# GRU scan keeps its recurrent state in transposed layout; gate activations are transposed instead, and the output add is split in two

A Trainium2 kernel in raw Bass, reviewed for correctness before it was run.

## The reference

~~~python
import numpy as np
import jax
import jax.numpy as jnp
def _softmax(x, axis=-1):
    return jax.nn.softmax(x, axis=axis)
def _gelu(x):
    return jax.nn.gelu(x, approximate=True)
def _silu(x):
    return jax.nn.silu(x)
def _sigmoid(x):
    return jax.nn.sigmoid(x)
def _layernorm(x, axis=-1, eps=1e-05):
    m = jnp.mean(x, axis=axis, keepdims=True)
    v = jnp.var(x, axis=axis, keepdims=True)
    return (x - m) / jnp.sqrt(v + eps)
def _scatter_add(tgt, idx, src, axis=0):
    return tgt.at[idx].add(src)
def _segment_sum(src, seg, n):
    return jax.ops.segment_sum(src, seg, n)
kernel_name = 'mk_cond_resid_d2_seqx_r4_f08289'
def setup_inputs(seed: int=0):
    np.random.seed(seed)
    _w = jnp.asarray
    def _rec_inputs():
        import jax
        import jax.numpy as jnp
        _rk = jax.random.key(seed)
        x = -0.0002928 + 1 * jax.random.normal(jax.random.fold_in(_rk, 1), (8, 512, 256), jnp.float32)
        _lenS = 512 - jax.random.randint(jax.random.fold_in(_rk, 7), (8,), 0, max(1, 512 // 4) + 1, jnp.int32)
        _lenS2 = 512 - jax.random.randint(jax.random.fold_in(_rk, 8), (8,), 0, max(1, 512 // 4) + 1, jnp.int32)
        cond_1024 = 0.0061147 + 1.02565 * jax.random.normal(jax.random.fold_in(_rk, 11), (8, 256), jnp.float32)
        return (x, cond_1024)
    x, cond_1024 = _rec_inputs()
    def _L0_cond_setup():
        import jax, jax.numpy as jnp
        import numpy as np
        D, HS, HE, E, K = (256, 512, 256, 8, 2)
        B, T = (4, 256)
        N_SHARED = 1
        key = jax.random.key(seed)
        ks = jax.random.split(key, 9)
        g = lambda k, shape, s: jax.random.normal(k, shape, jnp.float32) * s
        return {'x': g(ks[0], (B, T, D), 1.0), 't_emb': g(ks[1], (B, D), 1.0), 'router_W': g(ks[2], (2 * D, E), 0.01), 'router_bias': jnp.zeros((E,), jnp.float32), 'w1': g(ks[3], (D, HS), 0.02), 'w3': g(ks[4], (D, HS), 0.02), 'w2': g(ks[5], (HS, D), 0.02), 'W1e': g(ks[6], (E, D, HE), 0.02), 'W2e': g(ks[7], (E, HE, D), 0.02)}
    _L0_cond_all = _L0_cond_setup()
    _L0_cond_in = {k: v for k, v in _L0_cond_all.items() if k in ('router_W', 'router_bias', 'w1', 'w3', 'w2', 'W1e', 'W2e')}
    del _L0_cond_all
    def _L1_cond_setup():
        import jax, jax.numpy as jnp
        import numpy as np
        B, T, C = (64, 128, 256)
        key = jax.random.key(seed)
        ks = jax.random.split(key, 17)
        s_in = 1.0 / np.sqrt(C)
        def lin(kw, kb, fan_in):
            s = 1.0 / np.sqrt(fan_in)
            W = jax.random.uniform(kw, (C, fan_in), jnp.float32, -s, s)
            b = jax.random.uniform(kb, (C,), jnp.float32, -s, s)
            return (W, b)
        Wxz, bxz = lin(ks[0], ks[1], C)
        Whz, bhz = lin(ks[2], ks[3], C)
        Wxr, bxr = lin(ks[4], ks[5], C)
        Whr, bhr = lin(ks[6], ks[7], C)
        Wxh, bxh = lin(ks[8], ks[9], C)
        Whh, bhh = lin(ks[10], ks[11], C)
        Whq, bhq = lin(ks[12], ks[13], C)
        X = jax.random.normal(ks[14], (B, T, C), jnp.float32)
        h0 = jax.random.normal(ks[15], (B, C), jnp.float32)
        return {'X': X, 'h0': h0, 'Wxz': Wxz, 'bxz': bxz, 'Whz': Whz, 'bhz': bhz, 'Wxr': Wxr, 'bxr': bxr, 'Whr': Whr, 'bhr': bhr, 'Wxh': Wxh, 'bxh': bxh, 'Whh': Whh, 'bhh': bhh, 'Whq': Whq, 'bhq': bhq}
    _L1_cond_all = _L1_cond_setup()
    _L1_cond_in = {k: v for k, v in _L1_cond_all.items() if k in ('Wxz', 'bxz', 'Whz', 'bhz', 'Wxr', 'bxr', 'Whr', 'bhr', 'Wxh', 'bxh', 'Whh', 'bhh', 'Whq', 'bhq')}
    del _L1_cond_all
    return {'x': x, 'cond_1024': cond_1024, 'L0_cond_router_W': _L0_cond_in['router_W'], 'L0_cond_router_bias': _L0_cond_in['router_bias'], 'L0_cond_w1': _L0_cond_in['w1'], 'L0_cond_w3': _L0_cond_in['w3'], 'L0_cond_w2': _L0_cond_in['w2'], 'L0_cond_W1e': _L0_cond_in['W1e'], 'L0_cond_W2e': _L0_cond_in['W2e'], 'L1_cond_Wxz': _L1_cond_in['Wxz'], 'L1_cond_bxz': _L1_cond_in['bxz'], 'L1_cond_Whz': _L1_cond_in['Whz'], 'L1_cond_bhz': _L1_cond_in['bhz'], 'L1_cond_Wxr': _L1_cond_in['Wxr'], 'L1_cond_bxr': _L1_cond_in['bxr'], 'L1_cond_Whr': _L1_cond_in['Whr'], 'L1_cond_bhr': _L1_cond_in['bhr'], 'L1_cond_Wxh': _L1_cond_in['Wxh'], 'L1_cond_bxh': _L1_cond_in['bxh'], 'L1_cond_Whh': _L1_cond_in['Whh'], 'L1_cond_bhh': _L1_cond_in['bhh'], 'L1_cond_Whq': _L1_cond_in['Whq'], 'L1_cond_bhq': _L1_cond_in['bhq']}
def reference(x, cond_1024, L0_cond_router_W, L0_cond_router_bias, L0_cond_w1, L0_cond_w3, L0_cond_w2, L0_cond_W1e, L0_cond_W2e, L1_cond_Wxz, L1_cond_bxz, L1_cond_Whz, L1_cond_bhz, L1_cond_Wxr, L1_cond_bxr, L1_cond_Whr, L1_cond_bhr, L1_cond_Wxh, L1_cond_bxh, L1_cond_Whh, L1_cond_bhh, L1_cond_Whq, L1_cond_bhq):
    import jax
    import jax.numpy as jnp
    def _L0_cond_ref(x, t_emb, router_W, router_bias, w1, w3, w2, W1e, W2e):
        import jax, jax.numpy as jnp
        import numpy as np
        D, HS, HE, E, K = (256, 512, 256, 8, 2)
        B, T = (4, 256)
        N_SHARED = 1
        Bb, Tt, C = x.shape
        xf = x.reshape(-1, C)
        tf = jnp.broadcast_to(t_emb[:, None, :], (Bb, Tt, C)).reshape(-1, C)
        N = xf.shape[0]
        shared = jax.nn.silu(xf @ w1) * (xf @ w3) @ w2
        s = jax.nn.sigmoid((jnp.concatenate([xf, tf], axis=-1) @ router_W).astype(jnp.float32))
        sel_scores = s + router_bias
        _, topk_idx = jax.lax.top_k(sel_scores, K)
        s_sel = jnp.take_along_axis(s, topk_idx, axis=1)
        denom = s_sel.sum(axis=1, keepdims=True)
        gates = jnp.where(denom > 1e-09, s_sel / (denom + 1e-09), 1.0 / K).astype(x.dtype)
        combine = jnp.zeros((N, E), x.dtype).at[jnp.arange(N)[:, None], topk_idx].add(gates)
        h = jax.nn.gelu(jnp.einsum('nc,ech->enh', xf, W1e), approximate=False)
        y = jnp.einsum('enh,ehc->enc', h, W2e)
        routed = jnp.einsum('ne,enc->nc', combine, y)
        return ((shared + routed) / (N_SHARED + K)).reshape(Bb, Tt, C)
    def _L1_cond_ref(X, h0, Wxz, bxz, Whz, bhz, Wxr, bxr, Whr, bhr, Wxh, bxh, Whh, bhh, Whq, bhq):
        import jax, jax.numpy as jnp
        import numpy as np
        B, T, C = (64, 128, 256)
        Xz = jnp.einsum('btc,hc->tbh', X, Wxz) + bxz
        Xr = jnp.einsum('btc,hc->tbh', X, Wxr) + bxr
        Xh = jnp.einsum('btc,hc->tbh', X, Wxh) + bxh
        def step(H, xs):
            xz, xr, xh = xs
            Z = jax.nn.sigmoid(xz + H @ Whz.T + bhz)
            R = jax.nn.sigmoid(xr + H @ Whr.T + bhr)
            H_tilda = jnp.tanh(xh + R * H @ Whh.T + bhh)
            H_new = Z * H + (1.0 - Z) * H_tilda
            Y = H_new @ Whq.T + bhq
            return (H_new, Y)
        _, Ys = jax.lax.scan(step, h0, (Xz, Xr, Xh))
        return jnp.transpose(Ys, (1, 0, 2))
    x = x + _L0_cond_ref(x, cond_1024, L0_cond_router_W, L0_cond_router_bias, L0_cond_w1, L0_cond_w3, L0_cond_w2, L0_cond_W1e, L0_cond_W2e)
    x = x + _L1_cond_ref(x, cond_1024, L1_cond_Wxz, L1_cond_bxz, L1_cond_Whz, L1_cond_bhz, L1_cond_Wxr, L1_cond_bxr, L1_cond_Whr, L1_cond_bhr, L1_cond_Wxh, L1_cond_bxh, L1_cond_Whh, L1_cond_bhh, L1_cond_Whq, L1_cond_bhq)
    return x
_drawn_inputs = setup_inputs
def setup_inputs(seed=0):
    import zlib
    import numpy as np
    out = dict(_drawn_inputs(seed))
    spreads = {'L0_cond_router_bias': (0.0, 0.554)}
    factors = {'cond_1024': 2.983,
     'L0_cond_router_W': 8.0,
     'L0_cond_w1': 7.149,
     'L0_cond_w3': 7.03,
     'L0_cond_w2': 7.05,
     'L0_cond_W1e': 4.449,
     'L0_cond_W2e': 4.341,
     'L1_cond_bxz': 47.982,
     'L1_cond_Whz': 4.074,
     'L1_cond_bhz': 52.178,
     'L1_cond_Wxr': 40.356,
     'L1_cond_bxr': 64.0,
     'L1_cond_Whr': 64.0,
     'L1_cond_bhr': 64.0,
     'L1_cond_bxh': 20.631,
     'L1_cond_bhh': 21.956,
     'L1_cond_Whh': 3.397,
     'L1_cond_bhq': 5.762}
    for name, (base, spread) in spreads.items():
        noise = np.random.default_rng([zlib.crc32(name.encode()), seed]).standard_normal(out[name].shape)
        drawn = base * np.exp(spread * noise) if base else spread * noise
        out[name] = jnp.asarray(drawn.astype(out[name].dtype))
    for name, factor in factors.items():
        out[name] = (out[name] * factor).astype(out[name].dtype)
    return out
~~~

## The kernel before

This version passed the check below.

~~~python
import concourse.bass as bass
from concourse import mybir
from contextlib import ExitStack
def moe_then_gru(nc, x, cond, router_w, router_b, w1, w3, w2, we1, we2,
                 wxz, bxz, whz, bhz, wxr, bxr, whr, bhr, wxh, bxh, whh, bhh, whq, bhq, out):
    F32 = mybir.dt.float32
    ALU = mybir.AluOpType
    ACT = mybir.ActivationFunctionType
    AX = mybir.AxisListType
    B, T, C = x.shape
    P = 128
    TS = P // B
    NT = T // TS
    KC = C // P
    HS = w1.shape[1]
    NE = we1.shape[0]
    HE = we1.shape[2]
    NSH = HS // P
    NUP = NSH + NE
    NDN = 1 + NE
    NG = 4
    GW = C // NG
    Q = 32
    NI = GW // Q
    GATES = 3
    RW = GATES * GW
    TOP_K = 2
    HALF = TS // 2
    ctx = ExitStack()
    with ctx:
        def sb(name, shape):
            return ctx.enter_context(nc.sbuf_tensor(name, shape, F32))
        def sem(name):
            return ctx.enter_context(nc.semaphore(name))
        x_all = sb("x_all", [P, NT, C])
        xT_all = sb("xT_all", [P, NT, KC, P])
        cond_tok = sb("cond_tok", [P, C])
        condT = sb("condT", [P, KC, P])
        rw_sb = sb("rw_sb", [P, 2 * KC, NE])
        rbias = sb("rbias", [P, NE])
        w1_sb = sb("w1_sb", [P, KC, HS])
        w3_sb = sb("w3_sb", [P, KC, HS])
        w2_sb = sb("w2_sb", [P, NSH, C])
        we1_sb = sb("we1_sb", [P, NE, KC, HE])
        we2_sb = sb("we2_sb", [P, NE, HE // P, C])
        raw = [sb(f"raw{i}", [P, KC, C]) for i in range(7)]
        ordered = {r: sb(f"ordered{r}", [P, KC, C]) for r in (1, 3, 5, 6)}
        wxT = sb("wxT", [P, KC, NG, GATES, GW])
        whT = sb("whT", [P, GATES, NI, C])
        wqT = sb("wqT", [P, NI, C])
        bias_x = sb("bias_x", [P, NG, GATES, GW])
        bias_h = sb("bias_h", [P, NG, GATES, GW])
        bias_q = sb("bias_q", [P, C])
        ident = sb("ident", [P, P])
        zeros = sb("zeros", [P, P])
        rank = sb("rank", [P, NE])
        logits = sb("logits", [P, NT, NE])
        rbase = sb("rbase", [P, NE])
        score = sb("score", [P, NT, NE])
        sel = sb("sel", [P, NT, NE])
        hit = sb("hit", [P, NT, NE])
        first = sb("first", [P, NT, NE])
        mask = sb("mask", [P, NT, NE])
        gates_all = sb("gates_all", [P, NT, NE])
        best = sb("best", [P, NT])
        den = sb("den", [P, NT])
        rden = sb("rden", [P, NT])
        okay = sb("okay", [P, NT])
        xT_cur = sb("xT_cur", [P, KC, P])
        x_cur = sb("x_cur", [P, C])
        gates_cur = sb("gates_cur", [P, NE])
        sig = sb("sig", [P, NSH, P])
        hid = sb("hid", [P, NUP, 2 * P])
        acc = sb("acc", [P, C])
        x1_cur = sb("x1_cur", [P, C])
        x1T = sb("x1T", [P, KC, P])
        xproj = sb("xproj", [P, NG, RW])
        xs = sb("xs", [P, TS, RW])
        state = sb("state", [P, 2, NI, Q])
        h0_rows = sb("h0_rows", [P, NI, Q])
        t_r = sb("t_r", [P, NI, Q])
        t_z = sb("t_z", [P, NI, Q])
        t_h = sb("t_h", [P, NI, Q])
        rh = sb("rh", [P, NI, Q])
        rhT = sb("rhT", [P, NI, Q])
        zs = sb("zs", [P, NI, Q])
        cand = sb("cand", [P, NI, Q])
        hist = sb("hist", [P, TS, NI, Q])
        yst = sb("yst", [P, NI, P])
        x_res = sb("x_res", [P, C])
        y_bias = sb("y_bias", [P, C])
        y_out = sb("y_out", [P, C])
        bank = [ctx.enter_context(nc.psum_tensor(f"bank{i}", [P, 512], F32)) for i in range(8)]
        r_ps, zc_ps = bank[0], bank[1]
        up_ps = bank[2:5]
        dn_ps = bank[5:7]
        misc = bank[7]
        tr_ps = bank[2:6]
        by_token = nc.dram_tensor("gate_inputs_by_token", [P, NG, RW], F32, kind="Internal").ap()
        ld_x = sem("ld_x")
        ld_router = sem("ld_router")
        ld_gru = sem("ld_gru")
        ld_bias = sem("ld_bias")
        ld_w13 = sem("ld_w13")
        ld_w2 = sem("ld_w2")
        ld_we1 = sem("ld_we1")
        ld_we2 = sem("ld_we2")
        ident0 = sem("ident0")
        ident_ready = sem("ident_ready")
        consts_ready = sem("consts_ready")
        ordered_done = sem("ordered_done")
        tr_done = sem("tr_done")
        tr_act = sem("tr_act")
        tr_dve = sem("tr_dve")
        logits_done = sem("logits_done")
        logits_ready = sem("logits_ready")
        score_ready = sem("score_ready")
        gates_ready = sem("gates_ready")
        dve_setup = sem("dve_setup")
        bias_ready = sem("bias_ready")
        xT_loaded = sem("xT_loaded")
        xg_loaded = sem("xg_loaded")
        up_done = sem("up_done")
        sig_done = sem("sig_done")
        silu_done = sem("silu_done")
        shared_ready = sem("shared_ready")
        gelu_ready = sem("gelu_ready")
        dn_done = sem("dn_done")
        acc_done = sem("acc_done")
        x1_done = sem("x1_done")
        x1_stored = sem("x1_stored")
        x1T_done = sem("x1T_done")
        x1T_ready = sem("x1T_ready")
        xp_done = sem("xp_done")
        xp_ready = sem("xp_ready")
        xp_stored = sem("xp_stored")
        xs_first = sem("xs_first")
        xs_second = sem("xs_second")
        bits_set = sem("bits_set")
        seeded_r = sem("seeded_r")
        seeded_zc = sem("seeded_zc")
        hT_ready = sem("hT_ready")
        r_done = sem("r_done")
        z_done = sem("z_done")
        c_done = sem("c_done")
        tr_ready = sem("tr_ready")
        tz_ready = sem("tz_ready")
        th_ready = sem("th_ready")
        rh_done = sem("rh_done")
        rhT_ready = sem("rhT_ready")
        cand_done = sem("cand_done")
        state_done = sem("state_done")
        yst_ready = sem("yst_ready")
        y_done = sem("y_done")
        x_res_loaded = sem("x_res_loaded")
        y_bias_done = sem("y_bias_done")
        y_ready = sem("y_ready")
        out_stored = sem("out_stored")
        XG = NT * KC // 4
        WORDER = [(0, "x", 0), (2, "x", 1), (4, "x", 2), (1, "h", 0), (3, "h", 1), (5, "h", 2), (6, "q", 0)]
        WSCALE = {"x": [1.0, 1.0, 1.0], "h": [0.5, 0.5, 0.25], "q": [0.5]}
        WGROUPS = [(r, kind, gate, k) for r, kind, gate in WORDER for k in range(KC)]
        NTR = XG + 1 + len(WGROUPS)
        gru_w = [wxr, whr, wxz, whz, wxh, whh, whq]
        gate_bx = [bxr, bxz, bxh]
        gate_bh = [bhr, bhz, bhh]
        LDX, LDR, LDG = 16 * B, 16 * (2 + B), 16 * (7 + NG)
        LDB = 16 * (2 * GATES * 1 + 1)
        def evacuate(m):
            src = tr_ps[m % 4]
            if m < XG:
                n = 4 // KC
                return xT_all[:, m * n:(m + 1) * n, :, :].rearrange("p n k t -> p (n k t)"), src[:, 0:512], 1.0
            if m == XG:
                return condT[:, :, :].rearrange("p k t -> p (k t)"), src[:, 0:C], 1.0
            _, kind, gate, k = WGROUPS[m - XG - 1]
            s = WSCALE[kind][gate]
            if kind == "x":
                return wxT[:, k, :, gate, :], src[:, 0:C].rearrange("p (j n) -> p j n", j=NG), s
            if kind == "h":
                return whT[:, gate, k, :], src[:, 0:C], s
            return wqT[:, k, :], src[:, 0:C], s
        XP_STEP = 2
        Y_STEP = XP_STEP + KC * GATES
        UP_MM = 2 * KC
        UP_GAP1 = {0: range(0, 2), 1: range(7, 9)}
        UP_GAP2 = {0: range(2, 7), **{s: range(4 + 5 * s, min(9 + 5 * s, NUP * UP_MM)) for s in range(1, 9)}}
        ACT_GAP1 = {1: [0], 2: [2], 3: [3], 4: [4, 5], 5: [6], 6: [7], 7: [8], 8: [9, 10], 9: [11]}
        ACT_GAP2 = {1: [1]}
        SILU_GAP1 = {1: 0, 2: 2, 3: 3}
        SILU_GAP2 = {1: 1}
        DN_GAP1 = {10: [("shared", 2)], 11: [(0, 1)], 12: [(2, 0)], 13: [(3, 1)], 14: [(5, 0)], 15: [(6, 1)]}
        DN_GAP2 = {9: [("shared", 0), ("shared", 1)], 10: [("shared", 3), (0, 0)], 11: [(1, 0), (1, 1)],
                   12: [(2, 1), (3, 0)], 13: [(4, 0), (4, 1)], 14: [(5, 1), (6, 0)], 15: [(7, 0), (7, 1)]}
        ADD_GAP1 = {12: 2, 14: 5}
        ADD_GAP2 = {10: 0, 11: 1, 12: 3, 13: 4, 14: 6, 15: 7}
        def stages(n):
            return 0 <= n < NT, n + 2 < NT, 0 <= n + 1 < NT, 0 <= n - 1 < NT
        def iterations(eng, body):
            for n in (-2, -1, 0, 1):
                body(n, *stages(n), n + 3 < NT)
            with eng.Fori(2, NT - 3) as i:
                body(i, True, True, True, True, True)
            for n in range(NT - 3, NT + 1):
                body(n, *stages(n), n + 3 < NT)
        def above(n, least):
            return n >= least if isinstance(n, int) else True
        block = ctx.enter_context(nc.Block())
        @block.sync
        def _(sp):
            for b in range(B):
                sp.dma_start(x_all[b * TS:(b + 1) * TS, :, :],
                             x[b, :, :].rearrange("(n t) c -> t n c", t=TS)).then_inc(ld_x, 16)
            sp.dma_start(rw_sb[:, :, :], router_w.rearrange("(k p) e -> p k e", p=P)).then_inc(ld_router, 16)
            sp.dma_start(rbias[:, :], router_b.rearrange("(a e) -> a e", a=1).to_broadcast([P, NE])).then_inc(ld_router, 16)
            for b in range(B):
                sp.dma_start(cond_tok[b * TS:(b + 1) * TS, :],
                             cond[b:b + 1, :].to_broadcast([TS, C])).then_inc(ld_router, 16)
            for r in range(7):
                sp.dma_start(raw[r][:, :, :], gru_w[r].rearrange("(o p) c -> p o c", p=P)).then_inc(ld_gru, 16)
            sp.wait_ge(consts_ready, 1)
            for j in range(NG):
                sp.dma_start(h0_rows[Q * j:Q * j + B, :, :], cond[:, GW * j:GW * (j + 1)].rearrange("b (i q) -> b i q", i=NI)).then_inc(ld_gru, 16)
            sp.dma_start(w1_sb[:, :, :], w1.rearrange("(k p) h -> p k h", p=P)).then_inc(ld_w13, 16)
            sp.dma_start(w3_sb[:, :, :], w3.rearrange("(k p) h -> p k h", p=P)).then_inc(ld_w13, 16)
            sp.dma_start(we1_sb[:, :, :, :], we1.rearrange("e (k p) h -> p e k h", p=P)).then_inc(ld_we1, 16)
            sp.dma_start(w2_sb[:, :, :], w2.rearrange("(k p) c -> p k c", p=P)).then_inc(ld_w2, 16)
            sp.dma_start(we2_sb[:, :, :, :], we2.rearrange("e (k p) c -> p e k c", p=P)).then_inc(ld_we2, 16)
            for gate in range(GATES):
                for dst, src in ((bias_x, gate_bx[gate]), (bias_h, gate_bh[gate])):
                    sp.dma_start(dst[:, :, gate, :], src.rearrange("(a j n) -> a j n", a=1, j=NG)
                                 .to_broadcast([P, NG, GW])).then_inc(ld_bias, 16)
            sp.dma_start(bias_q[:, :], bhq.rearrange("(a c) -> a c", a=1).to_broadcast([P, C])).then_inc(ld_bias, 16)
            sp.wait_ge(tr_act, 1)
            sp.dma_start(xT_cur[:, :, :], xT_all[:, 0, :, :]).then_inc(xT_loaded, 16)
            def gate_rows(half, done):
                for j in range(NG):
                    src = by_token[:, j, :].rearrange("(b t) c -> b t c", b=B)[:, half * HALF:(half + 1) * HALF, :]
                    sp.dma_start(xs[Q * j:Q * j + B, half * HALF:(half + 1) * HALF, :], src).then_inc(done, 16)
            def body(n, scan, moe, proj, outs, more):
                if moe:
                    if above(n, -1):
                        sp.wait_ge(x1_done, n + 2)
                    sp.wait_ge(gates_ready, 1)
                    sp.dma_start(x_cur[:, :], x_all[:, bass.ds(n + 2, 1), :].rearrange("p a c -> p (a c)")).then_inc(xg_loaded, 16)
                    sp.dma_start(gates_cur[:, :], gates_all[:, bass.ds(n + 2, 1), :].rearrange("p a c -> p (a c)")).then_inc(xg_loaded, 16)
                if proj:
                    sp.wait_ge(x1_done, n + 2)
                    sp.dma_start(x_all[:, bass.ds(n + 1, 1), :].rearrange("p a c -> p (a c)"), x1_cur[:, :]).then_inc(x1_stored, 16)
                if outs:
                    if above(n, 2):
                        sp.wait_ge(y_ready, n - 1)
                    if not proj:
                        sp.wait_ge(x1_stored, 16 * n)
                    sp.dma_start(x_res[:, :], x_all[:, bass.ds(n - 1, 1), :].rearrange("p a c -> p (a c)")).then_inc(x_res_loaded, 16)
                if proj:
                    sp.wait_ge(xp_ready, GATES * (n + 2))
                    sp.dma_start(by_token, xproj[:, :, :]).then_inc(xp_stored, 16)
                    sp.wait_ge(xp_stored, 16 * (n + 2))
                    gate_rows(0, xs_first)
                if outs:
                    sp.wait_ge(y_ready, n)
                    sp.dma_start(out_tile(n - 1), y_out[:, :]).then_inc(out_stored, 16)
                if more:
                    sp.wait_ge(up_done, NUP * (n + 3))
                    sp.dma_start(xT_cur[:, :, :], xT_all[:, bass.ds(n + 3, 1), :, :].rearrange("p a k t -> p (a k) t")).then_inc(xT_loaded, 16)
                if proj:
                    if scan:
                        sp.wait_ge(seeded_zc, TS * (n + 1))
                    gate_rows(1, xs_second)
            def out_tile(n):
                return out[:, bass.ds(n * TS, TS), :]
            iterations(sp, body)
            sp.wait_ge(out_stored, 16 * NT)
        @block.gpsimd
        def _(pool):
            pool.memset(h0_rows[:, :, :], 0.0).then_inc(ident0, 1)
            pool.memset(ident[:, :], 0.0).then_inc(ident0, 1)
            pool.wait_ge(ident0, 2)
            pool.affine_select(out=ident[:, :], in_=ident[:, :], compare_op=ALU.not_equal, fill=1.0, base=0,
                               pattern=[[-1, P]], channel_multiplier=1).then_inc(ident_ready, 1)
            for e in range(NE):
                pool.memset(rank[:, e:e + 1], float(NE - e)).then_inc(ident0, 1)
            pool.memset(zeros[:, :], 0.0).then_inc(ident0, 1)
            pool.memset(xs[:, :, :], 0.0).then_inc(ident0, 1)
            pool.wait_ge(ident0, 2 + NE + 2)
            pool.drain().then_inc(consts_ready, 1)
            pool.wait_ge(ld_gru, LDG)
            for r, w in ordered.items():
                for o in range(KC):
                    pool.tensor_copy(w[:, o, :].rearrange("p (i j c) -> p i j c", i=NI, j=NG),
                                     raw[r][:, o, :].rearrange("p (j i c) -> p i j c", j=NG, i=NI)).then_inc(ordered_done, 1)
        @block.scalar
        def _(act):
            for m in range(0, NTR, 2):
                act.wait_ge(tr_done, m + 1)
                dst, src, s = evacuate(m)
                act.activation(dst, src, ACT.Copy, scale=s).then_inc(tr_act, 1)
            act.wait_ge(logits_ready, 1)
            act.activation(score[:, :, :], logits[:, :, :], ACT.Sigmoid).then_inc(score_ready, 1)
            def consume_up(n, u):
                ps = up_ps[u % len(up_ps)]
                act.wait_ge(up_done, NUP * (n + 2) + u + 1)
                if u < NSH:
                    act.activation(sig[:, u, :], ps[:, 0:P], ACT.Tanh, scale=0.5).then_inc(sig_done, 1)
                else:
                    act.activation(hid[:, u, :], ps[:, 0:2 * P], ACT.Gelu).then_inc(gelu_ready, 1)
            def seed(n, s, ps, cols, used, done):
                if s == 0:
                    act.wait_ge(xs_first, 16 * NG * (n + 1))
                if s == HALF:
                    act.wait_ge(xs_second, 16 * NG * (n + 1))
                if isinstance(n, int) and n == 0 and s == 0:
                    act.wait_ge(bits_set, 2)
                    act.wait_ge(consts_ready, 1)
                else:
                    act.wait_ge(used, TS * n + s)
                act.activation(ps[:, 0:cols.stop - cols.start], xs[:, s, cols], ACT.Copy).then_inc(done, 1)
            def seed_r(n, s):
                seed(n, s, r_ps, slice(0, GW), tr_ready, seeded_r)
            def seed_zc(n, s):
                seed(n, s, zc_ps, slice(GW, RW), th_ready, seeded_zc)
            def body(n, scan, moe, proj, outs, more):
                for s in range(TS):
                    after = (n, s + 1) if s + 1 < TS and scan else (n + 1, 0) if s + 1 == TS and proj else None
                    if scan:
                        act.wait_ge(r_done, TS * n + s + 1)
                        act.activation(t_r[:, :, :].rearrange("p i q -> p (i q)"), r_ps[:, 0:GW], ACT.Tanh, scale=0.5).then_inc(tr_ready, 1)
                    if after:
                        seed_r(*after)
                    if scan:
                        act.wait_ge(z_done, TS * n + s + 1)
                        act.activation(t_z[:, :, :].rearrange("p i q -> p (i q)"), zc_ps[:, 0:GW], ACT.Tanh, scale=0.5).then_inc(tz_ready, 1)
                    if outs and s == 0:
                        act.wait_ge(hT_ready, NI * (TS * n + 1))
                        if above(n, 2):
                            act.wait_ge(y_done, n - 1)
                        act.activation(yst[:, :, :].rearrange("p i (b t) -> p i b t", b=B),
                                       hist[:, :, :, 0:B].rearrange("p t i b -> p i b t"), ACT.Copy).then_inc(yst_ready, 1)
                    if moe:
                        for u in ACT_GAP1.get(s, []):
                            consume_up(n, u)
                    if scan:
                        act.wait_ge(c_done, TS * n + s + 1)
                        act.activation(t_h[:, :, :].rearrange("p i q -> p (i q)"), zc_ps[:, GW:2 * GW], ACT.Tanh).then_inc(th_ready, 1)
                    if after:
                        seed_zc(*after)
                    if moe:
                        for u in ACT_GAP2.get(s, []):
                            consume_up(n, u)
                    if proj and s == XP_STEP - 1:
                        act.wait_ge(x1T_done, n + 2)
                        act.activation(x1T[:, :, :].rearrange("p k t -> p (k t)"), misc[:, 0:C], ACT.Copy)\
                           .then_inc(x1T_ready, 1)
            iterations(act, body)
        @block.vector
        def _(dve):
            chain = [0]
            def link(ins):
                chain[0] += 1
                ins.then_inc(dve_setup, 1)
                dve.wait_ge(dve_setup, chain[0])
            for m in range(1, NTR, 2):
                dve.wait_ge(tr_done, m + 1)
                dst, src, s = evacuate(m)
                dve.tensor_scalar(dst, src, s, None, ALU.mult).then_inc(tr_dve, 1)
            dve.wait_ge(ld_router, LDR)
            dve.wait_ge(consts_ready, 1)
            dve.wait_ge(logits_done, 1)
            over_tiles = lambda a: a.rearrange("p (a e) -> p a e", a=1).to_broadcast([P, NT, NE])
            over_experts = lambda a: a.rearrange("p (n a) -> p n a", a=1).to_broadcast([P, NT, NE])
            link(dve.tensor_copy(rbase[:, :], misc[:, NT * NE:(NT + 1) * NE]))
            dve.tensor_tensor(logits[:, :, :], misc[:, 0:NT * NE].rearrange("p (n e) -> p n e", e=NE),
                              over_tiles(rbase[:, :]), ALU.add).then_inc(logits_ready, 1)
            dve.wait_ge(score_ready, 1)
            link(dve.tensor_tensor(sel[:, :, :], score[:, :, :], over_tiles(rbias[:, :]), ALU.add))
            for k in range(TOP_K):
                link(dve.tensor_reduce(best[:, :], sel[:, :, :], AX.X, ALU.max))
                link(dve.tensor_tensor(hit[:, :, :], sel[:, :, :], over_experts(best[:, :]), ALU.is_equal))
                link(dve.tensor_tensor(hit[:, :, :], hit[:, :, :], over_tiles(rank[:, :]), ALU.mult))
                link(dve.tensor_reduce(best[:, :], hit[:, :, :], AX.X, ALU.max))
                link(dve.tensor_tensor(first[:, :, :], hit[:, :, :], over_experts(best[:, :]), ALU.is_equal))
                if k == 0:
                    link(dve.tensor_copy(mask[:, :, :], first[:, :, :]))
                    link(dve.scalar_tensor_tensor(sel[:, :, :], first[:, :, :], -1e30, sel[:, :, :], ALU.mult, ALU.add))
                else:
                    link(dve.tensor_tensor(mask[:, :, :], mask[:, :, :], first[:, :, :], ALU.add))
            link(dve.tensor_tensor(score[:, :, :], score[:, :, :], mask[:, :, :], ALU.mult))
            link(dve.tensor_reduce(den[:, :], score[:, :, :], AX.X, ALU.add))
            link(dve.tensor_scalar(okay[:, :], den[:, :], 1e-9, None, ALU.is_gt))
            link(dve.tensor_scalar(rden[:, :], den[:, :], 1e-9, None, ALU.add))
            link(dve.reciprocal(rden[:, :], rden[:, :]))
            link(dve.tensor_tensor(rden[:, :], rden[:, :], okay[:, :], ALU.mult))
            link(dve.tensor_scalar(okay[:, :], okay[:, :], -1.0 / TOP_K, 1.0 / TOP_K, ALU.mult, ALU.add))
            link(dve.tensor_tensor(score[:, :, :], score[:, :, :], over_experts(rden[:, :]), ALU.mult))
            link(dve.tensor_tensor(mask[:, :, :], mask[:, :, :], over_experts(okay[:, :]), ALU.mult))
            dve.tensor_tensor(gates_all[:, :, :], score[:, :, :], mask[:, :, :], ALU.add).then_inc(gates_ready, 1)
            dve.wait_ge(ld_bias, LDB)
            dve.tensor_tensor(bias_x[:, :, :, :], bias_x[:, :, :, :], bias_h[:, :, :, :], ALU.add).then_inc(bias_ready, 1)
            dve.wait_ge(ld_gru, LDG)
            for i in range(NI):
                dve.tensor_scalar(state[:, 0, i, :], h0_rows[:, i, :], 2.0, None, ALU.mult).then_inc(state_done, 1)
            for i in range(NI):
                dve.wait_ge(state_done, i + 1)
                dve.transpose(hist[:, TS - 1, i, :], state[:, 0, i, :]).then_inc(hT_ready, 1)
            def shared_hidden(n, u):
                ps = up_ps[u % len(up_ps)]
                dve.wait_ge(sig_done, NSH * (n + 2) + u + 1)
                dve.scalar_tensor_tensor(hid[:, u, P:2 * P], sig[:, u, :], 1.0, ps[:, 0:P], ALU.add, ALU.mult)\
                   .then_inc(silu_done, 1)
                dve.wait_ge(silu_done, NSH * (n + 2) + u + 1)
                dve.tensor_tensor(hid[:, u, 0:P], hid[:, u, P:2 * P], ps[:, P:2 * P], ALU.mult).then_inc(shared_ready, 1)
            def accumulate(n, g):
                ps = dn_ps[g % 2]
                dve.wait_ge(dn_done, NDN * (n + 2) + g + 1)
                if g == 0:
                    if above(n, -1):
                        dve.wait_ge(x1_done, n + 2)
                    dve.tensor_scalar(acc[:, :], ps[:, 0:C], 0.5, None, ALU.mult).then_inc(acc_done, 1)
                    return
                if g == 1:
                    dve.wait_ge(xg_loaded, 32 * (n + 3))
                dve.wait_ge(acc_done, NDN * (n + 2) + g)
                dve.scalar_tensor_tensor(acc[:, :], ps[:, 0:C], gates_cur[:, g - 1:g], acc[:, :],
                                         ALU.mult, ALU.add).then_inc(acc_done, 1)
            def finish_x1(n):
                dve.wait_ge(acc_done, NDN * (n + 2))
                if above(n, 0):
                    dve.wait_ge(x1T_done, n + 1)
                    dve.wait_ge(x1_stored, 16 * (n + 1))
                dve.scalar_tensor_tensor(x1_cur[:, :], acc[:, :], 1.0 / (1 + TOP_K), x_cur[:, :],
                                         ALU.mult, ALU.add).then_inc(x1_done, 1)
            def add_bias(n, q):
                dve.wait_ge(xp_done, GATES * (n + 1) + q + 1)
                if isinstance(n, int) and n == -1:
                    dve.wait_ge(bias_ready, 1)
                else:
                    dve.wait_ge(xp_stored, 16 * (n + 1))
                    dve.wait_ge(xs_second, 16 * NG * (n + 1))
                    if q == GATES - 1:
                        dve.wait_ge(seeded_zc, TS * n + HALF)
                cols = slice(q * C, (q + 1) * C)
                dve.tensor_tensor(xproj[:, :, :].rearrange("p j c -> p (j c)")[:, cols],
                                  misc[:, 0:C],
                                  bias_x[:, :, :, :].rearrange("p j g c -> p (j g c)")[:, cols],
                                  ALU.add).then_inc(xp_ready, 1)
            def finish_out(n):
                dve.wait_ge(y_done, n)
                if above(n, 2):
                    dve.wait_ge(y_ready, n - 1)
                dve.tensor_tensor(y_bias[:, :], misc[:, 0:C], bias_q[:, :], ALU.add).then_inc(y_bias_done, 1)
                dve.wait_ge(y_bias_done, n)
                dve.wait_ge(x_res_loaded, 16 * n)
                if above(n, 2):
                    dve.wait_ge(out_stored, 16 * (n - 1))
                dve.tensor_tensor(y_out[:, :], y_bias[:, :], x_res[:, :], ALU.add).then_inc(y_ready, 1)
            def body(n, scan, moe, proj, outs, more):
                for s in range(TS):
                    old, new = state[:, s % 2, :, :], state[:, (s + 1) % 2, :, :]
                    g = NI * (TS * n + s)
                    if scan:
                        dve.wait_ge(tr_ready, TS * n + s + 1)
                        for i in range(NI):
                            dve.scalar_tensor_tensor(rh[:, i, :], t_r[:, i, :], 1.0, old[:, i, :], ALU.add, ALU.mult)\
                               .then_inc(rh_done, 1)
                        for i in range(NI):
                            dve.wait_ge(rh_done, g + i + 1)
                            dve.transpose(rhT[:, i, :], rh[:, i, :]).then_inc(rhT_ready, 1)
                        dve.wait_ge(tz_ready, TS * n + s + 1)
                        dve.scalar_tensor_tensor(zs[:, :, :], t_z[:, :, :], 1.0, old, ALU.add, ALU.mult)
                    if s == 0 and proj:
                        accumulate(n - 1, NDN - 1)
                    if moe and s in SILU_GAP1:
                        shared_hidden(n, SILU_GAP1[s])
                    if moe and s in ADD_GAP1:
                        accumulate(n, ADD_GAP1[s])
                    if scan:
                        dve.wait_ge(th_ready, TS * n + s + 1)
                        for i in range(NI):
                            dve.scalar_tensor_tensor(cand[:, i, :], t_z[:, i, :], -1.0, t_h[:, i, :], ALU.add, ALU.mult)\
                               .then_inc(cand_done, 1)
                        for i in range(NI):
                            dve.wait_ge(cand_done, g + i + 1)
                            dve.scalar_tensor_tensor(new[:, i, :], zs[:, i, :], 0.5, cand[:, i, :], ALU.mult, ALU.subtract)\
                               .then_inc(state_done, 1)
                        for i in range(NI):
                            dve.wait_ge(state_done, g + NI + i + 1)
                            dve.transpose(hist[:, s, i, :], new[:, i, :]).then_inc(hT_ready, 1)
                    if s == 0 and proj:
                        finish_x1(n)
                    if moe and s in SILU_GAP2:
                        shared_hidden(n, SILU_GAP2[s])
                    if proj and s >= XP_STEP and (s - XP_STEP) % 2 == 1 and s < Y_STEP:
                        add_bias(n, (s - XP_STEP) // 2)
                    if outs and s == Y_STEP + NI - 1:
                        finish_out(n)
                    if moe and s in ADD_GAP2:
                        accumulate(n, ADD_GAP2[s])
            iterations(dve, body)
        @block.tensor
        def _(pe):
            pe.wait_ge(ident_ready, 1)
            pe.wait_ge(consts_ready, 1)
            for p in (r_ps, zc_ps):
                pe.matmul(p[:, 0:2 * GW], zeros[:, :], zeros[:, 0:2 * GW], start=True, stop=True).then_inc(bits_set, 1)
            def transposes(m):
                if m >= 4:
                    pe.wait_ge(tr_act if m % 2 == 0 else tr_dve, (m - 4) // 2 + 1)
                dst = tr_ps[m % 4]
                if m < XG:
                    blocks = [x_all[:, (4 * m + i) // KC, ((4 * m + i) % KC) * P:((4 * m + i) % KC + 1) * P] for i in range(4)]
                elif m == XG:
                    blocks = [cond_tok[:, k * P:(k + 1) * P] for k in range(KC)]
                else:
                    r, kind, gate, k = WGROUPS[m - XG - 1]
                    blocks = [(raw[r] if kind == "x" else ordered[r])[:, o, k * P:(k + 1) * P] for o in range(KC)]
                for i, blk in enumerate(blocks):
                    last = pe.transpose(dst[:, i * P:(i + 1) * P], blk, ident[:, :])
                last.then_inc(tr_done, 1)
            pe.wait_ge(ld_x, LDX)
            for m in range(XG):
                transposes(m)
            pe.wait_ge(ld_router, LDR)
            transposes(XG)
            pe.wait_ge(ld_gru, LDG)
            pe.wait_ge(ordered_done, len(ordered) * KC)
            for m in range(XG + 1, NTR):
                transposes(m)
            pe.wait_ge(tr_act, XG // 2 + 1)
            pe.wait_ge(tr_dve, XG // 2)
            for k in range(KC):
                pe.matmul(misc[:, NT * NE:(NT + 1) * NE], condT[:, k, :], rw_sb[:, KC + k, :], start=(k == 0), stop=(k == KC - 1))
            for n in range(NT):
                for k in range(KC):
                    last = pe.matmul(misc[:, n * NE:(n + 1) * NE], xT_all[:, n, k, :], rw_sb[:, k, :],
                                     start=(k == 0), stop=(k == KC - 1))
            last.then_inc(logits_done, 1)
            pe.wait_ge(tr_act, (NTR + 1) // 2)
            pe.wait_ge(tr_dve, NTR // 2)
            def up(n, m):
                u, half, k = m // UP_MM, m % UP_MM // KC, m % KC
                ring = len(up_ps)
                if m % UP_MM == 0:
                    if u == 0:
                        pe.wait_ge(xT_loaded, 16 * (n + 3))
                    if u < ring:
                        if above(n, -1):
                            pe.wait_ge(gelu_ready, NE * (n + 2) + u + 1 - ring)
                    elif u - ring < NSH:
                        pe.wait_ge(shared_ready, NSH * (n + 2) + u + 1 - ring)
                    else:
                        pe.wait_ge(gelu_ready, NE * (n + 2) + u + 1 - ring - NSH)
                if u < NSH:
                    w = (w1_sb, w3_sb)[half][:, k, u * P:(u + 1) * P]
                else:
                    w = we1_sb[:, u - NSH, k, half * P:(half + 1) * P]
                last = pe.matmul(up_ps[u % ring][:, half * P:(half + 1) * P], w, xT_cur[:, k, :],
                                 start=(k == 0), stop=(k == KC - 1))
                if m % UP_MM == UP_MM - 1:
                    last.then_inc(up_done, 1)
            def down_shared(n, u):
                if u == 0:
                    if above(n, -1):
                        pe.wait_ge(acc_done, NDN * (n + 2))
                pe.wait_ge(shared_ready, NSH * (n + 2) + u + 1)
                last = pe.matmul(dn_ps[0][:, 0:C], hid[:, u, 0:P], w2_sb[:, u, :], start=(u == 0), stop=(u == NSH - 1))
                if u == NSH - 1:
                    last.then_inc(dn_done, 1)
            def down(n, e, k):
                if k == 0:
                    pe.wait_ge(gelu_ready, NE * (n + 2) + e + 1)
                    if e > 0:
                        pe.wait_ge(acc_done, NDN * (n + 2) + e)
                last = pe.matmul(dn_ps[(1 + e) % 2][:, 0:C], hid[:, NSH + e, k * P:(k + 1) * P], we2_sb[:, e, k, :],
                                 start=(k == 0), stop=(k == HE // P - 1))
                if k == HE // P - 1:
                    last.then_inc(dn_done, 1)
            def transpose_x1(n):
                pe.wait_ge(x1_done, n + 2)
                if above(n, 2):
                    pe.wait_ge(y_bias_done, n - 1)
                elif above(n, 0):
                    pe.wait_ge(xp_ready, GATES * (n + 1))
                else:
                    pe.wait_ge(logits_ready, 1)
                for k in range(KC):
                    last = pe.transpose(misc[:, k * P:(k + 1) * P], x1_cur[:, k * P:(k + 1) * P], ident[:, :])
                last.then_inc(x1T_done, 1)
            def project(n, q, k):
                if k == 0:
                    if q == 0:
                        pe.wait_ge(x1T_ready, n + 2)
                    if q > 0 or above(n, 0):
                        pe.wait_ge(xp_ready, GATES * (n + 1) + q)
                last = pe.matmul(misc[:, 0:C], x1T[:, k, :],
                                 wxT[:, k, :, :, :].rearrange("p j g c -> p (j g c)")[:, q * C:(q + 1) * C],
                                 start=(k == 0), stop=(k == KC - 1))
                if k == KC - 1:
                    last.then_inc(xp_done, 1)
            def output(n, i, proj):
                if i == 0:
                    pe.wait_ge(yst_ready, n)
                    if proj:
                        pe.wait_ge(xp_ready, GATES * (n + 2))
                    else:
                        pe.wait_ge(y_bias_done, n - 1)
                last = pe.matmul(misc[:, 0:C], yst[:, i, :], wqT[:, i, :], start=(i == 0), stop=(i == NI - 1))
                if i == NI - 1:
                    last.then_inc(y_done, 1)
            def gate_product(ps, col, gate, lhsT, i):
                for j in range(NG):
                    last = pe.matmul(ps[Q * j:Q * j + B, col:col + GW], lhsT[:, i, 0:B],
                                     whT[:, gate, i, j * GW:(j + 1) * GW], start=False, stop=(i == NI - 1),
                                     tile_position=(0, Q * j), skip_group_check=True)
                return last
            def body(n, scan, moe, proj, outs, more):
                for s in range(TS):
                    hT = hist[:, (s - 1) % TS, :, :]
                    g = NI * (TS * n + s)
                    if scan:
                        for i in range(NI):
                            pe.wait_ge(hT_ready, g + i + 1)
                            if i == 0:
                                pe.wait_ge(seeded_r, TS * n + s + 1)
                            last = gate_product(r_ps, 0, 0, hT, i)
                        last.then_inc(r_done, 1)
                        pe.wait_ge(seeded_zc, TS * n + s + 1)
                        for i in range(NI):
                            last = gate_product(zc_ps, 0, 1, hT, i)
                        last.then_inc(z_done, 1)
                    if proj and s == XP_STEP - 1:
                        transpose_x1(n)
                    if proj and XP_STEP <= s < Y_STEP:
                        project(n, (s - XP_STEP) // 2, (s - XP_STEP) % 2)
                    if outs and Y_STEP <= s < Y_STEP + NI:
                        output(n, s - Y_STEP, proj)
                    if moe:
                        for m in UP_GAP1.get(s, []):
                            up(n, m)
                        for e, k in DN_GAP1.get(s, []):
                            down_shared(n, k) if e == "shared" else down(n, e, k)
                    if scan:
                        for i in range(NI):
                            pe.wait_ge(rhT_ready, g + i + 1)
                            if i == 0:
                                pe.wait_ge(tz_ready, TS * n + s + 1)
                            last = gate_product(zc_ps, GW, 2, rhT, i)
                        last.then_inc(c_done, 1)
                    if moe:
                        for m in UP_GAP2.get(s, []):
                            up(n, m)
                        for e, k in DN_GAP2.get(s, []):
                            down_shared(n, k) if e == "shared" else down(n, e, k)
            pe.wait_ge(ld_w13, 32)
            pe.wait_ge(ld_we1, 16)
            pe.wait_ge(ld_w2, 16)
            pe.wait_ge(ld_we2, 16)
            iterations(pe, body)
_INS = ['x', 'cond_1024', 'L0_cond_router_W', 'L0_cond_router_bias', 'L0_cond_w1', 'L0_cond_w3', 'L0_cond_w2',
        'L0_cond_W1e', 'L0_cond_W2e', 'L1_cond_Wxz', 'L1_cond_bxz', 'L1_cond_Whz', 'L1_cond_bhz', 'L1_cond_Wxr',
        'L1_cond_bxr', 'L1_cond_Whr', 'L1_cond_bhr', 'L1_cond_Wxh', 'L1_cond_bxh', 'L1_cond_Whh', 'L1_cond_bhh',
        'L1_cond_Whq', 'L1_cond_bhq']
def kernel(**inputs):
    import numpy as np
    import concourse.bacc as bacc
    from concourse.bass_utils import run_bass_kernel_spmd
    nc = bacc.Bacc("TRN2", target_bir_lowering=False, num_devices=1)
    arrays, args = {}, []
    for name in _INS:
        a = np.ascontiguousarray(inputs[name])
        arrays[f"in_{name}"] = a
        args.append(nc.dram_tensor(f"in_{name}", a.shape, mybir.dt.from_np(a.dtype), kind="ExternalInput").ap())
    args.append(nc.dram_tensor("out_0", arrays["in_x"].shape, mybir.dt.float32, kind="ExternalOutput").ap())
    moe_then_gru(nc, *args)
    r = run_bass_kernel_spmd(nc, [arrays], core_ids=[0])
    return r.results[0]["out_0"]
~~~

## The change

The recurrent state now lives only in `hist`, already in the layout that TensorE needs as a stationary operand. The gate tanh outputs `t_r`, `t_z` and `t_h` are transposed as soon as they arrive, and the elementwise work then runs on `B` columns instead of `Q`. This takes the transpose of the new state off the end of each step and shrinks `hist`, `rhT` and the state temporaries. The final residual add is split from `finish_out` into `add_x1`, one step later and in a gap where VectorE waits for the candidate gate.

~~~diff
--- before.py
+++ after.py
@@ -75,18 +75,20 @@
         x1_cur = sb("x1_cur", [P, C])
         x1T = sb("x1T", [P, KC, P])
         xproj = sb("xproj", [P, NG, RW])
         xs = sb("xs", [P, TS, RW])
-        state = sb("state", [P, 2, NI, Q])
         h0_rows = sb("h0_rows", [P, NI, Q])
         t_r = sb("t_r", [P, NI, Q])
         t_z = sb("t_z", [P, NI, Q])
         t_h = sb("t_h", [P, NI, Q])
-        rh = sb("rh", [P, NI, Q])
-        rhT = sb("rhT", [P, NI, Q])
-        zs = sb("zs", [P, NI, Q])
-        cand = sb("cand", [P, NI, Q])
-        hist = sb("hist", [P, TS, NI, Q])
+        t_rT = sb("t_rT", [P, NI, Q])
+        t_zT = sb("t_zT", [P, NI, Q])
+        t_hT = sb("t_hT", [P, NI, Q])
+        rhT = sb("rhT", [P, NI, B])
+        zsT = sb("zsT", [P, NI, B])
+        candT = sb("candT", [P, NI, B])
+        h0T = sb("h0T", [P, NI, Q])
+        hist = sb("hist", [P, TS, NI, B])
         yst = sb("yst", [P, NI, P])
         x_res = sb("x_res", [P, C])
         y_bias = sb("y_bias", [P, C])
         y_out = sb("y_out", [P, C])
@@ -145,12 +147,13 @@
         c_done = sem("c_done")
         tr_ready = sem("tr_ready")
         tz_ready = sem("tz_ready")
         th_ready = sem("th_ready")
-        rh_done = sem("rh_done")
+        trT_done = sem("trT_done")
+        tzT_done = sem("tzT_done")
+        thT_done = sem("thT_done")
         rhT_ready = sem("rhT_ready")
         cand_done = sem("cand_done")
-        state_done = sem("state_done")
         yst_ready = sem("yst_ready")
         y_done = sem("y_done")
         x_res_loaded = sem("x_res_loaded")
         y_bias_done = sem("y_bias_done")
@@ -335,9 +338,9 @@
                         act.wait_ge(hT_ready, NI * (TS * n + 1))
                         if above(n, 2):
                             act.wait_ge(y_done, n - 1)
                         act.activation(yst[:, :, :].rearrange("p i (b t) -> p i b t", b=B),
-                                       hist[:, :, :, 0:B].rearrange("p t i b -> p i b t"), ACT.Copy).then_inc(yst_ready, 1)
+                                       hist[:, :, :, :].rearrange("p t i b -> p i b t"), ACT.Copy).then_inc(yst_ready, 1)
                     if moe:
                         for u in ACT_GAP1.get(s, []):
                             consume_up(n, u)
                     if scan:
@@ -397,13 +400,11 @@
             dve.tensor_tensor(gates_all[:, :, :], score[:, :, :], mask[:, :, :], ALU.add).then_inc(gates_ready, 1)
             dve.wait_ge(ld_bias, LDB)
             dve.tensor_tensor(bias_x[:, :, :, :], bias_x[:, :, :, :], bias_h[:, :, :, :], ALU.add).then_inc(bias_ready, 1)
             dve.wait_ge(ld_gru, LDG)
+            link(dve.transpose(h0T[:, :, :].rearrange("p i q -> p (i q)"), h0_rows[:, :, :].rearrange("p i q -> p (i q)")))
             for i in range(NI):
-                dve.tensor_scalar(state[:, 0, i, :], h0_rows[:, i, :], 2.0, None, ALU.mult).then_inc(state_done, 1)
-            for i in range(NI):
-                dve.wait_ge(state_done, i + 1)
-                dve.transpose(hist[:, TS - 1, i, :], state[:, 0, i, :]).then_inc(hT_ready, 1)
+                dve.tensor_scalar(hist[:, TS - 1, i, :], h0T[:, i, 0:B], 2.0, None, ALU.mult).then_inc(hT_ready, 1)
             def shared_hidden(n, u):
                 ps = up_ps[u % len(up_ps)]
                 dve.wait_ge(sig_done, NSH * (n + 2) + u + 1)
                 dve.scalar_tensor_tensor(hid[:, u, P:2 * P], sig[:, u, :], 1.0, ps[:, 0:P], ALU.add, ALU.mult)\
@@ -448,45 +449,51 @@
                 dve.wait_ge(y_done, n)
                 if above(n, 2):
                     dve.wait_ge(y_ready, n - 1)
                 dve.tensor_tensor(y_bias[:, :], misc[:, 0:C], bias_q[:, :], ALU.add).then_inc(y_bias_done, 1)
+            def add_x1(n):
                 dve.wait_ge(y_bias_done, n)
                 dve.wait_ge(x_res_loaded, 16 * n)
                 if above(n, 2):
                     dve.wait_ge(out_stored, 16 * (n - 1))
                 dve.tensor_tensor(y_out[:, :], y_bias[:, :], x_res[:, :], ALU.add).then_inc(y_ready, 1)
             def body(n, scan, moe, proj, outs, more):
                 for s in range(TS):
-                    old, new = state[:, s % 2, :, :], state[:, (s + 1) % 2, :, :]
+                    old, new = hist[:, (s - 1) % TS, :, :], hist[:, s, :, :]
                     g = NI * (TS * n + s)
                     if scan:
                         dve.wait_ge(tr_ready, TS * n + s + 1)
                         for i in range(NI):
-                            dve.scalar_tensor_tensor(rh[:, i, :], t_r[:, i, :], 1.0, old[:, i, :], ALU.add, ALU.mult)\
-                               .then_inc(rh_done, 1)
-                        for i in range(NI):
-                            dve.wait_ge(rh_done, g + i + 1)
-                            dve.transpose(rhT[:, i, :], rh[:, i, :]).then_inc(rhT_ready, 1)
+                            dve.transpose(t_rT[:, i, :], t_r[:, i, :]).then_inc(trT_done, 1)
+                        for i in range(NI):
+                            dve.wait_ge(trT_done, g + i + 1)
+                            dve.scalar_tensor_tensor(rhT[:, i, :], t_rT[:, i, 0:B], 1.0, old[:, i, :], ALU.add, ALU.mult)\
+                               .then_inc(rhT_ready, 1)
                         dve.wait_ge(tz_ready, TS * n + s + 1)
-                        dve.scalar_tensor_tensor(zs[:, :, :], t_z[:, :, :], 1.0, old, ALU.add, ALU.mult)
+                        dve.transpose(t_zT[:, :, :].rearrange("p i q -> p (i q)"), t_z[:, :, :].rearrange("p i q -> p (i q)"))\
+                           .then_inc(tzT_done, 1)
+                        dve.wait_ge(tzT_done, TS * n + s + 1)
+                        dve.scalar_tensor_tensor(zsT[:, :, :], t_zT[:, :, 0:B], 1.0, old, ALU.add, ALU.mult)
                     if s == 0 and proj:
                         accumulate(n - 1, NDN - 1)
+                    if outs and s == Y_STEP + NI:
+                        add_x1(n)
                     if moe and s in SILU_GAP1:
                         shared_hidden(n, SILU_GAP1[s])
                     if moe and s in ADD_GAP1:
                         accumulate(n, ADD_GAP1[s])
                     if scan:
                         dve.wait_ge(th_ready, TS * n + s + 1)
                         for i in range(NI):
-                            dve.scalar_tensor_tensor(cand[:, i, :], t_z[:, i, :], -1.0, t_h[:, i, :], ALU.add, ALU.mult)\
+                            dve.transpose(t_hT[:, i, :], t_h[:, i, :]).then_inc(thT_done, 1)
+                        for i in range(NI):
+                            dve.wait_ge(thT_done, g + i + 1)
+                            dve.scalar_tensor_tensor(candT[:, i, :], t_zT[:, i, 0:B], -1.0, t_hT[:, i, 0:B], ALU.add, ALU.mult)\
                                .then_inc(cand_done, 1)
                         for i in range(NI):
                             dve.wait_ge(cand_done, g + i + 1)
-                            dve.scalar_tensor_tensor(new[:, i, :], zs[:, i, :], 0.5, cand[:, i, :], ALU.mult, ALU.subtract)\
-                               .then_inc(state_done, 1)
-                        for i in range(NI):
-                            dve.wait_ge(state_done, g + NI + i + 1)
-                            dve.transpose(hist[:, s, i, :], new[:, i, :]).then_inc(hT_ready, 1)
+                            dve.scalar_tensor_tensor(new[:, i, :], zsT[:, i, :], 0.5, candT[:, i, :], ALU.mult, ALU.subtract)\
+                               .then_inc(hT_ready, 1)
                     if s == 0 and proj:
                         finish_x1(n)
                     if moe and s in SILU_GAP2:
                         shared_hidden(n, SILU_GAP2[s])
@@ -608,9 +615,9 @@
                 if i == NI - 1:
                     last.then_inc(y_done, 1)
             def gate_product(ps, col, gate, lhsT, i):
                 for j in range(NG):
-                    last = pe.matmul(ps[Q * j:Q * j + B, col:col + GW], lhsT[:, i, 0:B],
+                    last = pe.matmul(ps[Q * j:Q * j + B, col:col + GW], lhsT[:, i, :],
                                      whT[:, gate, i, j * GW:(j + 1) * GW], start=False, stop=(i == NI - 1),
                                      tile_position=(0, Q * j), skip_group_check=True)
                 return last
             def body(n, scan, moe, proj, outs, more):
~~~

## The check

The check is the build for the chip, then a run in the instruction-level simulator with its race detector on. The run must end, and the outputs must be finite and agree with the reference within bounds. The ways it can end:

A. it passes
B. a data race: two accesses to the same memory (SBUF, PSUM or DRAM) that nothing orders, a PSUM bank conflict among them
C. a semaphore race: a wait that different increments can meet, or an increment or clear that is not ordered with a wait and can change what the wait sees
D. deadlock or hang: instructions wait on each other for ever, whether the build finds the cycle, the simulator stops, or the run times out
E. NaN or inf turns up in an output or on the way
F. wrong values: finite, but they differ from the reference by more than the check allows
G. a read of memory that was never written or still holds another tile's data, or an access out of bounds
H. the build refuses the kernel: no space, an operand or instruction that the hardware rules do not allow, or a check of the builder such as low-precision accumulation
I. the chip stops the program with an error

## The review, before the run

Sizes: B=8, TS=16, NT=32, NI=2, Q=32, GW=64, NG=4, Y_STEP=8.

**Layout.** `t_r` holds batch b, channel 64j+32i+q at partition 32j+b, free (i,q). Transposing its 32×32 blocks puts that value at partition 32j+q, column b. The old `hist` had this layout, and `whT` and `wqT` are unchanged. `t_rT[:, i, 0:B]`, `old[:, i, :]` and `rhT[:, i, :]` are all [128,8]. The z operands are all [128,2,8].

`gate_product` now takes `lhsT[:, i, :]`, which is 8 columns as before. The `yst` rearrange drops only the `0:B` slice.

**Algebra.** The state is 2h, and 0.5·(1+tz)·S − (tz−1)·th is unchanged. The initial value is `2.0 * h0T[:, i, 0:B]`.

**Uninitialised data.** The transposes read all 32 rows of each quadrant. Rows 8–31 come from PSUM seeded with the zero-filled `xs`, so they are finite, and their columns are never used. `h0_rows` is memset before its DMAs. `hist` slot 15 is written at setup and the other slots before any read.

**RAW on `old`.** VectorE no longer waits on its own state write. The ordering is now indirect:
- The `new` write increments `hT_ready`.
- PE waits `g + i + 1`. With 2 setup increments and 2 per step, both halves of step k−1 are done at 2k+2.
- `r_done`, then ACT's `tr_ready`, then VectorE's `tr_ready` wait complete the chain.

It covers both values of i and the first step.

**Other same-engine RAW.**
- `t_rT` waits `trT_done` at g+i+1, with 2 increments per step.
- `t_zT` waits `tzT_done` at 16n+s+1, with 1 per step.
- `t_hT` waits `thT_done` at g+i+1.
- `candT` waits `cand_done`. `zsT` carries no increment, but it precedes `candT` in the queue, so the `cand_done` wait covers it, as it did for `zs`.
- `h0T` goes through `link`.

Counts match on every trip, including the register-valued loop, and each semaphore has one producer engine.

**WAR.**
- `hist[:, 0]` of tile n is written after `th_ready`. ACT issues the `yst` copy before the `t_h` activation that raises it, so the copy is finished.
- `rhT` is rewritten after `tr_ready` of the next step, which follows PE's candidate product in PE order.
- `t_r`, `t_z` and `t_h` are rewritten only after PE work that waited on `hT_ready`. That increment follows every VectorE read of them.
- `t_rT`, `t_zT`, `t_hT`, `zsT` and `candT` are private to VectorE and covered by the same loop through PE and ACT.

**Split output add.** `finish_out` runs at s=9 and `add_x1` at s=10, which is below 16, also in the last body n=32. `add_x1` waits `y_bias_done` n, `x_res_loaded` 16n and `out_stored` 16(n−1). The `x_res` load needs `x1_done` n+2 (s=0) and `y_ready` n−1 (the previous body).

SP's wait for `y_ready` n only moves one step later. Neither the `xs` second half nor `xT_cur` is needed before the next body, so no cycle forms. `y_bias` is protected by the retained `y_ready` n−1 wait, and `misc` by `y_bias_done`.

**PSUM.** Bank users and their semaphores are unchanged. SBUF use falls and the semaphore count rises by one. No reference to `state`, `rh`, `zs`, `cand` or `state_done` remains.

**Least trusted.** The [128,64] `dve.transpose` used for `t_zT` and `h0T` is new; earlier calls were [128,32]. The Trainium skill's VectorE page describes the operation as a grid of independently transposed 32×32 blocks. Flattening (i q) therefore gives two blocks, each staying in its own i. If the builder limited the width, this would be the failing line. The dtype was already in use.

Chances: A 90%, B 3%, C 1%, D 1%, E 0.5%, F 2%, G 0.5%, H 1.5%, I 0.5%.

Forecast: A

## The result

The version passed the check.

## Why

No run with a part left out is shown. Two facts are given: the earlier version passed, and this one passed. The rest is reading.

**The read of the old state.** Before, VectorE waited on `state_done` for its own state writes before it transposed them. Now the state is written straight into `hist` with `hT_ready`, and VectorE never waits on that semaphore. The order goes round through two other engines:
- PE runs `pe.wait_ge(hT_ready, g + i + 1)` for both values of `i`.
- `last.then_inc(r_done, 1)` sits on the final `i = 1` product.
- ACT waits `r_done` and raises `tr_ready`.
- VectorE waits `tr_ready` before it reads `old`.

Setup gives 2 increments and each step gives 2. At step k, counted over all tiles, PE therefore waits for 2k+2, which is every write through step k−1. Had `r_done` been raised after the `i = 0` products, this chain would not have covered the read of `old[:, 1, :]`; the `trT_done` wait, on transposes issued after the state writes, still would.

**The three new semaphores.** `trT_done` and `thT_done` rise twice a step and are awaited at `g + i + 1`. `tzT_done` rises once a step and is awaited at `TS * n + s + 1`. Copying `g + i + 1` to the `tzT_done` wait, where the loop above has left `i` at 1, would ask for 2 at the first step, when only 1 can exist, and the scan would hang.

**`zsT` has no increment.** Its reader waits on `cand_done`. `candT` is issued after `zsT` on the same in-order engine, so that wait stands for both. The earlier version used the same arrangement for `zs`.

**Reuse of `hist`.** ACT copies the finished tile to `yst` at `s == 0`. It issues that copy before the `t_h` activation that raises `th_ready`, and VectorE writes slot 0 only after `th_ready`. Placing the copy after that activation would have let the new tile overwrite slot 0 unordered.

**Reuse of the temporaries.** `rhT` is rewritten after the next `tr_ready`, which follows PE's candidate product in PE order. `t_r`, `t_z` and `t_h` are rewritten after PE work that waited on `hT_ready`.

**Layout and values.** Element (32j+b, i, q) goes to (32j+q, i, b) under 32×32 block transposes. Elementwise work commutes with that, so `t_rT[:, i, 0:B]` meets `old[:, i, :]` element for element, and `whT` and `wqT` need no change. The flattened transposes of `t_z` and `h0_rows` cover two blocks in each quadrant, each within its own `i`. Columns 8 to 31 come from zero-filled rows and are never read. Transposing with q and i in another order would have paired the wrong channels, giving finite wrong values if the build accepted it.

**The split output add.** `finish_out` runs at s = 9 and `add_x1` at s = 10, both below 16. The wait `dve.wait_ge(y_ready, n - 1)` stayed in `finish_out`, so `y_bias` is not overwritten before the previous add has read it. SP waits for `y_ready` slightly later, but `gate_rows(0, xs_first)` precedes that wait, and the second half is needed only in the next body.

The pass does not show which of these orders the race detector relied on, nor whether the change made the kernel faster.

## On a chip

The wait on `cand_done` stands in for the completion of `zsT`, so it rests on VectorE finishing instructions in issue order; the code relies on this and no chip run is shown. The Trainium skill's PSUM page says ACT-written seeds are accumulated onto only where the written bits are set, which the unchanged `bits_set` matmuls arrange. Timing on a chip is not run.

## The review in hindsight

The forecast was right. The deciding step was following the read of `old` after its direct wait had gone: from the write that raises `hT_ready`, through PE's `g + i + 1` and `r_done`, to `tr_ready`, with the count 2k+2 worked out and both values of `i` covered. Checking increments per step for each new semaphore ruled out a hang from a miscounted wait on them.

The place named as least trusted, the [128,64] `dve.transpose`, was accepted by the build, and the outputs were within bounds. The review supported it with the block description on the VectorE page.

One link was left thin. For `zsT` it says that it "precedes `candT` in the queue, so the `cand_done` wait covers it". Position in the queue alone is not completion; the step also needs instructions to finish in issue order. The review's appeal to `zs` in the passing version is what carries it.

## What to carry to other kernels

When a change removes an engine's wait on its own writes, find what replaces it, such as a chain through other engines, a wait on a later compute instruction of its own or an explicit drain, and count any wait in it for every slice and for the first step. Give each new semaphore its own increments per step before copying a wait expression from a neighbour. When data moves to a transposed layout, write out one element's partition and column at every operand, and check that the block transposes keep each block in its own index.
